# A change to a kernel

A Trainium2 kernel in Tile for eight cores. Each change is traced through the code before it is run; then its result is given, and at the end why.

## The inputs

From the reference program:

~~~python
kernel_name = 'mk_macaron_d1_jaxref_r8_4dd77e'
~~~

The reference program's inputs, by name, type and shape, before any split over the cores:

~~~text
L0_attn_x: bfloat16 [8, 512, 128]
L0_attn_w_q: bfloat16 [128, 128]
L0_attn_w_k: bfloat16 [128, 128]
L0_attn_w_v: bfloat16 [128, 128]
L0_attn_w_o: bfloat16 [128, 128]
L0_attn_rel_emb: bfloat16 [65, 8]
L0_ffn_Wg: bfloat16 [8, 128, 512]
L0_ffn_Wu: bfloat16 [8, 128, 512]
L0_ffn_Wd: bfloat16 [8, 512, 128]
~~~

## The kernel

This version passes the check below.

~~~python
from contextlib import nullcontext
import numpy as np
import ml_dtypes
import concourse.bass as bass
from concourse import mybir
ACT = mybir.ActivationFunctionType
ALU = mybir.AluOpType
BF = mybir.dt.bfloat16
F32 = mybir.dt.float32
I32 = mybir.dt.int32
L, C, H, D, E, F = 512, 128, 16, 8, 8, 512
NB = L // 128
HL = L // 2
def input_shard_spec():
    return {"L0_attn_x": (("core_a", "core_b", "hbm"), None, None)}
def _bf(a):
    return np.ascontiguousarray(a).astype(ml_dtypes.bfloat16)
def _consts():
    p = np.arange(128)
    d, j4, c4, h16 = p % 8, (p // 8) % 4, p // 32, p // 8
    inv = 1.0 / 10000.0 ** (np.arange(0, D, 2) / D)
    iv = inv[d // 2]
    angk = np.arange(L)[None, :] * iv[(p // 4) % 8][:, None]
    trigk = np.stack([np.cos(angk), np.sin(angk)], 1)
    qc = np.arange(128)
    pos = 16 * (qc // 4)[None, :] + 4 * c4[:, None] + (qc % 4)[None, :]
    angq = pos * iv[:, None]
    trigq = np.stack([np.cos(angq), np.sin(angq)], 1)
    trig = np.concatenate([trigq.reshape(128, 256), trigk.reshape(128, 1024)], 1)
    m4 = (j4[:, None] == np.arange(4)[None, :]) * 1.0
    sel = np.zeros((128, 4, 32))
    for c in range(4):
        for q in range(4):
            for dd in range(8):
                sel[32 * c + 8 * q + dd, c, dd] = 1.0
    p36 = np.zeros((128, 128))
    for i in range(4):
        for dd in range(8):
            p36[32 * i + dd, 8 * i + dd] = 1.0
        p36[32 * i + 8, 32 + i] = 1.0
    k, cc, bb, q4 = np.ogrid[0:128, 0:4, 0:8, 0:4]
    caus = (16 * bb + 4 * cc + q4 >= k) * 1.0
    a1 = np.zeros((128, 64))
    for j in range(32):
        a1[32 - j, j] += 1.0
        a1[0, j] -= 1.0
        a1[j + 1, 32 + j] += 1.0
        a1[0, 32 + j] -= 1.0
    same_d = d[:, None] == d[None, :]
    repq = np.stack([same_d & (c4[:, None] == c4[None, :]) & (j4[:, None] == j) for j in range(4)], 1) * 1.0
    cb = np.concatenate([sel.reshape(128, 128), p36, a1, repq.reshape(128, 512), caus.reshape(128, 128)], 1)
    return _bf(np.eye(128)), _bf(cb), m4.astype(np.float32), trig.astype(np.float32)
def kernel(tc, ins, outs):
    nc = tc.nc
    PE, DVE, SC, GP, SP = nc.tensor, nc.vector, nc.scalar, nc.gpsimd, nc.sync
    id_np, cb_np, cf_np, trig_np = _consts()
    id_d = nc.inline_tensor(id_np, name="cst_id")
    cb_d = nc.inline_tensor(cb_np, name="cst_bf")
    cf_d = nc.inline_tensor(cf_np, name="cst_f32")
    trig_d = nc.inline_tensor(trig_np, name="cst_trig")
    x_d = ins["L0_attn_x"]
    out_d = outs[0]
    WR = 272
    d_r = nc.dram_tensor("scr_r", [128 * WR], BF)
    d_t = nc.dram_tensor("scr_t", [128 * 1280], BF)
    d_j = nc.dram_tensor("scr_j", [256], BF)
    with tc.sbuf_pool(name="cst", bufs=1) as cst, tc.sbuf_pool(name="wrk", bufs=1) as wrk, tc.sbuf_pool(name="rot", bufs=3) as rot, tc.psum_pool(name="ps", bufs=1) as ps:
        x0 = cst.tile([128, NB, C], BF, name="x0")
        ident = cst.tile([128, 128], BF, name="ident")
        wg = cst.tile([128, E, F], BF, name="wg")
        wu = cst.tile([128, E, F], BF, name="wu")
        wd = cst.tile([128, E, 4, C], BF, name="wd")
        cb = cst.tile([128, cb_np.shape[1]], BF, name="cb")
        m4 = cst.tile([128, 4], F32, name="m4")
        trig = cst.tile([128, 1280], F32, name="trig")
        wqkvo = cst.tile([128, 4, C], BF, name="wqkvo")
        rel = cst.tile([33, D], BF, name="rel")
        rel0 = cst.tile([128, D], BF, name="rel0")
        zero = cst.tile([128, 1280], BF, name="zero")
        mhalf = cst.tile([128, 2], F32, name="mhalf")
        junk = cst.tile([128, 2], F32, name="junk")
        GP.memset(mhalf[:], -0.5)
        GP.memset(junk[:], 1.0)
        GP.tensor_tensor(junk[:, 0:1], junk[:, 0:1], mhalf[:, 0:1], ALU.pow)
        for hf in range(2):
            SP.dma_start(out=x0[:, 2 * hf:2 * hf + 2], in_=x_d[0, hf * HL:(hf + 1) * HL].rearrange("(p s) c -> p s c", s=2))
        SC.dma_start(out=ident[:], in_=id_d[:, :])
        def ld(eng, t, nm, e0, e1):
            if nm == "Wd":
                eng.dma_start(out=t[:, e0:e1], in_=ins["L0_ffn_Wd"][e0:e1].rearrange("e (p j) c -> p e j c", j=4))
            else:
                eng.dma_start(out=t[:, e0:e1], in_=ins["L0_ffn_" + nm][e0:e1].rearrange("e p f -> p e f"))
        ld(SP, wg, "Wg", 0, 1)
        ld(SC, wu, "Wu", 0, 1)
        ld(SC, wd, "Wd", 0, 1)
        ld(SP, wu, "Wu", 1, 2)
        for e0, e1 in ((1, 2), (2, 4), (4, 6), (6, 8)):
            ld(SP, wg, "Wg", e0, e1)
            if e0 > 1:
                ld(SP, wu, "Wu", e0, e1)
            ld(SP, wd, "Wd", e0, e1)
        SP.dma_start(out=rel[:], in_=ins["L0_attn_rel_emb"][0:33, :])
        for i, n in enumerate("qkvo"):
            SP.dma_start(out=wqkvo[:, i, :], in_=ins[f"L0_attn_w_{n}"][:, :])
        SP.dma_start(out=cb[:], in_=cb_d[:, :])
        SP.dma_start(out=m4[:], in_=cf_d[:, :])
        SP.dma_start(out=rel0[:], in_=ins["L0_attn_rel_emb"][0:1, :].to_broadcast([128, D]))
        SP.dma_start(out=trig[:], in_=trig_d[:, :])
        sel = cb[:, 0:128].rearrange("p (c r) -> p c r", c=4)
        p36, a1 = cb[:, 128:164], cb[:, 256:320]
        repq = cb[:, 320:832].rearrange("p (g m) -> p g m", g=4)
        caus = cb[:, 832:960].rearrange("p (c q) -> p c q", c=4)
        trigq = trig[:, 0:256].rearrange("p (t q) -> p t q", t=2)
        trigk = trig[:, 256:1280].rearrange("p (t l) -> p t l", t=2)
        wT = cst.tile([128, 6, C], BF, name="wT")
        rw = cst.tile([128, WR], BF, name="rw")
        tw = cst.tile([128, 1280], BF, name="tw")
        vs = cst.tile([128, NB, H, 32], BF, name="vs")
        warm = cst.tile([128, 8], F32, name="warm")
        DVE.memset(warm[:], 0.0)
        idle = cst.tile([128, 512], BF, name="idle")
        DVE.memset(idle[:], 0.0)
        SC.activation(warm[:], warm[:], ACT.Silu)
        def s_tile(nm):
            return ps.tile([128, 2, 512], F32, name=nm, tag="s", bufs=3)
        def y_tile(nm, tag, shape=(128, 512)):
            return ps.tile(list(shape), F32, name=nm, tag=tag, bufs=1)
        def ln_stats(xs, hf, nm, eng=DVE):
            st = wrk.tile([128, 2, 6], F32, name=f"st{nm}")
            mv = wrk.tile([128, 2, 2], F32, name=f"mv{nm}")
            hv = wrk.tile([128, 2], F32, name=f"hv{nm}")
            rs = wrk.tile([128, 2], F32, name=f"rs{nm}")
            xh = wrk.tile([128, 2, C], BF, name=f"xh{nm}")
            for b in range(2):
                DVE.bn_stats(out=st[:, b], in_=xs[:, 2 * hf + b])
            for b in range(2):
                DVE.bn_aggr(out=mv[:, b], in_=st[:, b])
            last[nm] = eng.tensor_scalar(hv[:], mv[:, :, 1], 1e-5, None, ALU.add)
            GP.tensor_tensor(rs[:], hv[:], mhalf[:], ALU.pow)
            for b in range(2):
                eng.tensor_scalar(xh[:, b], xs[:, 2 * hf + b], mv[:, b, 0:1], rs[:, b:b + 1], ALU.subtract, ALU.mult)
            return xh
        def ln_transpose(xh, tp, xT, token_order):
            for b in range(2):
                PE.transpose(tp[:, b * 128:(b + 1) * 128], xh[:, b], ident[:])
            if token_order:
                return DVE.tensor_copy(xT.rearrange("c (p s) -> c s p", s=2), tp[:, 0:HL].rearrange("c (s p) -> c s p", s=2))
            return DVE.tensor_copy(xT, tp[:, 0:HL])
        def keep_clock(t, n):
            for _ in range(n):
                PE.matmul(t, lhsT=idle[:, 0:128], rhs=idle[:, 0:t.shape[-1]], start=True, stop=True, skip_group_check=True)
        chains = []
        last = {}
        def tick():
            for g in list(chains):
                if next(g, "end") == "end":
                    chains.remove(g)
        def drain():
            while chains:
                tick()
        def ffn_stream(xT, y, nm, depth=2):
            pend = []
            started = [False, False]
            left = [E * 4 * 2] * 2
            def down(depth):
                if len(pend) <= depth:
                    return
                h, e, js, hs = pend.pop(0)
                for jj, j in enumerate(js):
                    for hi, hf in enumerate(hs):
                        for b in range(2):
                            left[hf] -= 1
                            col = (jj * len(hs) + hi) * HL + b * 128
                            PE.matmul(y[hf][:, b * 128:(b + 1) * 128], lhsT=h[:, col:col + 128], rhs=wd[:, e, j], start=not started[hf], stop=left[hf] < 2, skip_group_check=True)
                            started[hf] = True
            def step(e, js, hs, alt=False):
                p = s_tile("p" + nm)
                for w, t in ((wg, 0), (wu, 1)):
                    for jj, j in enumerate(js):
                        n = len(hs) * HL
                        PE.matmul(p[:, t, jj * n:(jj + 1) * n], lhsT=w[:, e, j:512:4], rhs=xT[:, hs[0] * HL:hs[0] * HL + n], start=jj == 0, stop=True, skip_group_check=True)
                s = rot.tile([128, 512], BF, name="s" + nm, tag="fs", bufs=6)
                h = rot.tile([128, 512], BF, name="h" + nm, tag="fh", bufs=7)
                w = slice(0, len(js) * len(hs) * HL)
                SC.activation(s[:, w], p[:, 0, w], ACT.Silu)
                if alt:
                    u = rot.tile([128, 512], BF, name="u" + nm, tag="fu", bufs=4)
                    SC.copy(out=u[:, w], in_=p[:, 1, w])
                    GP.tensor_tensor(h[:, w], u[:, w], s[:, w], ALU.mult)
                else:
                    DVE.tensor_tensor(h[:, w], p[:, 1, w], s[:, w], ALU.mult)
                pend.append((h, e, js, hs))
                down(depth)
            def flush(keep=0):
                while len(pend) > keep:
                    down(keep)
            return step, flush
        def prep_weights(aux):
            wps = aux[:, 128:384].bitcast(BF).rearrange("p (w c) -> p w c", w=4)
            for i in range(4):
                PE.transpose(wps[:, i], wqkvo[:, i], ident[:])
            DVE.tensor_scalar(wT[:, 0], wps[:, 0], float(D) ** -0.5, None, ALU.mult)
            DVE.tensor_copy(wT[:, 2].rearrange("p (r g) -> p g r", g=4), wps[:, 1].rearrange("p (g r) -> p g r", g=4))
            DVE.tensor_copy(wT[:, 4:6], wps[:, 2:4])
            yield
            for k, g in ((0, 1), (2, 4)):
                src = wT[:, k].rearrange("p (a t g) -> p a t g", t=2, g=g)
                dst = wT[:, k + 1].rearrange("p (a t g) -> p a t g", t=2, g=g)
                GP.tensor_scalar(dst[:, :, 0], src[:, :, 1], -1.0, None, ALU.mult)
                GP.tensor_copy(dst[:, :, 1], src[:, :, 0])
            GP.memset(zero[:], 0.0)
            SP.dma_start(out=d_r[:].rearrange("(p f) -> p f", p=128), in_=zero[:, 0:WR])
            SP.dma_start(out=d_t[:].rearrange("(p f) -> p f", p=128), in_=zero[:])
            GP.memset(vs[:], 0.0)
            GP.memset(vs[:, :, :, D:D + 1], 1.0)
            yield
            relrep = wrk.tile([33, 16, D], BF, name="relrep")
            GP.tensor_copy(relrep[:], rel[:].unsqueeze(1).to_broadcast([33, 16, D]))
            PE.matmul(aux[:, 384:416], lhsT=relrep[:].rearrange("p a b -> p (a b)"), rhs=a1[0:33, 32:64], start=True, stop=True)
            PE.matmul(aux[0:32, 416:424], lhsT=a1[0:33, 0:32], rhs=rel[:], start=True, stop=True)
            xr = wrk.tile([128, 32], BF, name="xr")
            DVE.tensor_copy(xr[:], aux[:, 384:416])
            xj = wrk.tile([32, D], BF, name="xj")
            DVE.tensor_copy(xj[:], aux[0:32, 416:424])
            SP.dma_start(out=d_j[:].rearrange("(j d) -> j d", d=D), in_=xj[:])
            SP.dma_start(out=bass.AP(d_r, 113, [[8 * WR + 1, 16], [WR, 8], [1, 32]]), in_=xr[:])
            SP.dma_start(out=bass.AP(d_t, 0, [[1288, 128], [1, 256]]), in_=bass.AP(d_j, 0, [[0, 128], [1, 256]]))
            SP.dma_start(out=rw[:], in_=d_r[:].rearrange("(p f) -> p f", p=128))
            SP.dma_start(out=tw[:], in_=d_t[:].rearrange("(p f) -> p f", p=128))
            yield
        qbd = [cst.tile([128, 4, 4, 64], BF, name=f"qbd{i}") for i in range(2)]
        qb4 = [cst.tile([128, 4, 4, 64], BF, name=f"qb4{i}") for i in range(2)]
        ktr = cst.tile([128, 4, L], BF, name="ktr")
        x1 = cst.tile([128, NB, C], F32, name="x1")
        x2 = cst.tile([128, NB, C], F32, name="x2")
        xTa = [cst.tile([128, HL], BF, name=f"xTa{i}") for i in range(2)]
        xTc = cst.tile([128, L], BF, name="xTc")
        def prep_attn(hf, tpb, pvb, pkb=None):
            t0 = hf * HL
            with tc.high_priority():
                xh = ln_stats(x1, hf, f"n{hf}", DVE if hf else GP)
            for _ in range(1 if hf else 7):
                yield
            def idle(n):
                for _ in range(0 if hf else n):
                    yield
            with tc.high_priority():
                ln_transpose(xh, tpb(), xTa[hf][:], True)
            yield
            xT = xTa[hf]
            def values(pv):
                for b in range(2):
                    PE.matmul(pv[:, b * 128:(b + 1) * 128], lhsT=xT[:, b * 128:(b + 1) * 128], rhs=wT[:, 4], start=b == 0, stop=True, skip_group_check=True)
                for b in range(2):
                    with tc.issue_after(last[hf].ins):
                        last[hf] = DVE.tensor_tensor(vs[:, 2 * hf + b, :, 0:D], pv[:, b * 128:(b + 1) * 128].rearrange("p (h d) -> p h d", d=D), rel0[:].unsqueeze(1).to_broadcast([128, H, D]), ALU.add)
            xc = xT[:].rearrange("p (n c q) -> p c n q", c=4, q=4)
            pq = s_tile("pq")
            pk = pkb if hf else pq[:, 1]
            for t in range(2):
                for g in range(4):
                    for c in range(4):
                        PE.matmul(pq[32 * c:32 * c + 32, 0, (t * 4 + g) * 64:(t * 4 + g + 1) * 64], lhsT=wT[:, t, 32 * g:32 * g + 32], rhs=xc[:, c], start=t == 0 and g == 0, stop=True, skip_group_check=True)
            for t in range(2):
                PE.matmul(pk[:, t * HL:(t + 1) * HL], lhsT=wT[:, 2 + t], rhs=xT[:], start=t == 0, stop=True, skip_group_check=True)
            if hf:
                yield
            kr = rot.tile([128, 2, HL], F32, name="kr", tag="kr", bufs=2)
            SC.copy(out=kr[:], in_=pk.rearrange("p (t l) -> p t l", t=2))
            kT = rot.tile([128, HL], BF, name="kT", tag="kT", bufs=2)
            GP.tensor_tensor(kr[:], kr[:], trigk[:, :, t0:t0 + HL], ALU.mult)
            GP.tensor_tensor(kT[:], kr[:, 0], kr[:, 1], ALU.add)
            for c in range(4):
                SP.dma_start(out=ktr[32 * c:32 * c + 32, :, t0:t0 + HL], in_=kT[:])
            urgent = tc.high_priority
            with urgent():
                tq = rot.tile([128, 2, 4, 64], F32, name="tq", tag="tk", bufs=2)
                for t in range(2):
                    DVE.tensor_tensor(tq[:, t], pq[:, 0, t * 256:(t + 1) * 256].rearrange("p (g q) -> p g q", g=4), trigq[:, t, hf * 64:hf * 64 + 64].unsqueeze(1).to_broadcast([128, 4, 64]), ALU.mult)
                qc = rot.tile([128, 4, 64], BF, name="qc", tag="qc", bufs=2)
                DVE.tensor_tensor(qc[:], tq[:, 0], tq[:, 1], ALU.add)
                for j in range(4):
                    last[hf] = DVE.tensor_scalar(qbd[hf][:, j], qc[:], m4[:, j:j + 1], None, ALU.mult)
            yield
            yield from idle(2)
            pb = s_tile("pb")
            for j in range(4):
                PE.matmul(pb[:, j // 2, (j % 2) * 256:(j % 2 + 1) * 256], lhsT=repq[:, j], rhs=qc[:].rearrange("p g q -> p (g q)"), start=j % 2 == 0, stop=True, skip_group_check=True)
            if hf:
                values(pk)
            with urgent(), tc.issue_after(last[hf].ins):
                DVE.tensor_tensor(
                    qb4[hf][:].rearrange("p j g (n q) -> p (j g n) q", q=4),
                    pb[:].rearrange("p a (m q) -> p (a m) q", q=4),
                    m4[:].unsqueeze(1).to_broadcast([128, 256, 4]),
                    ALU.mult,
                )
            yield
            if not hf:
                values(pvb())
            yield
        def block_cols(qb, kb):
            return range(8) if kb == qb else (range(2) if kb == qb - 1 else ())
        def scores(qb, kb, St=None, between=lambda: None):
            St = St or [s_tile("S"), s_tile("S")]
            score_sums(qb, kb, St)
            return exps(St, between)
        def exps(St, between):
            pt = rot.tile([128, 4, H, 32], BF, name="pt", tag="pt", bufs=6)
            for pr in range(2):
                pc = pt[:, 2 * pr:2 * pr + 2]
                SC.activation(pc.rearrange("p c h q -> p c (h q)"), St[pr][:], ACT.Exp)
                if pr == 0:
                    between()
            return pt
        def mask(qb, pt, prs=(0, 1)):
            for pr in prs:
                pc = pt[:, 2 * pr:2 * pr + 2]
                (DVE if pr or qb % 2 else GP).tensor_tensor(pc, pc, caus[:, 2 * pr:2 * pr + 2].unsqueeze(2).to_broadcast([128, 2, H, 32]), ALU.mult)
        def score_sums(qb, kb, St):
            hf, w = qb // 2, (qb % 2) * 32
            bs = block_cols(qb, kb)
            Sv = [St[c // 2][:, c % 2].rearrange("p (g j q) -> p g j q", g=4, j=4) for c in range(4)]
            for g in range(4):
                for c in range(4):
                    r = slice(32 * c, 32 * c + 32)
                    PE.matmul(Sv[c][:, g], lhsT=ktr[r, g, kb * 128:kb * 128 + 128], rhs=qbd[hf][r, :, g, w:w + 32], start=g == 0, stop=g == 3 and not bs, skip_group_check=True)
            for b in bs:
                c0 = (144 if kb == qb else 16) - 16 * b
                for c in range(4):
                    r = slice(32 * c, 32 * c + 32)
                    PE.matmul(Sv[c][:, :, :, 4 * b:4 * b + 4], lhsT=rw[r, c0:c0 + 128], rhs=qb4[hf][r, :, :, w + 4 * b:w + 4 * b + 4].rearrange("p j g q -> p g j q"), start=False, stop=b == bs[-1], skip_group_check=True)
        class Query:
            def __init__(self, qb, ctx=None, rb=None):
                self.qb = qb
                self.ctx = y_tile("ctx", "c", (128, 4, 128)) if ctx is None else ctx
                self.rb = rb
                self.rstart = [True] * 4
            def values(self, kb, pt):
                ctx = self.ctx
                for g in range(4):
                    for i in range(4):
                        h = 4 * g + i
                        PE.matmul(ctx[32 * i:32 * i + 32, g].rearrange("p (b c q) -> p c b q", c=4, q=4), lhsT=vs[:, kb, h], rhs=pt[:, :, h].rearrange("p c (b q) -> p c b q", q=4), start=kb == 0 and g == 0, stop=False, skip_group_check=True)
            def relative(self, kb, pt):
                qb = self.qb
                bs = block_cols(qb, kb)
                if bs and self.rb is None:
                    self.rb = y_tile("rb", "r", (128, 8, H, 4))
                for m in range(len(bs) * 4):
                    b, c = m // 4, m % 4
                    t0 = (4 * m + (0 if kb == qb else 128)) * D
                    PE.matmul(self.rb[32 * c:32 * c + 32, b], lhsT=tw[:, t0:t0 + 32], rhs=pt[:, c, :, 4 * b:4 * b + 4], start=self.rstart[c], stop=kb == qb, skip_group_check=True)
                    self.rstart[c] = False
            def finish(self):
                qb, ctx, rb = self.qb, self.ctx, self.rb
                mm = rot.tile([128, 8, H, 4], BF, name="mm", tag="mm", bufs=2)
                urgent = tc.high_priority if qb < 2 else nullcontext
                with urgent():
                    self.diag = DVE.tensor_tensor(mm[:].rearrange("p b h q -> p (b h) q"), rb[:].rearrange("p b h q -> p (b h) q"), m4[:].unsqueeze(1).to_broadcast([128, 128, 4]), ALU.mult)
                yield
                for c in range(4):
                    for i in range(4):
                        PE.matmul(
                            ctx[32 * i:32 * i + 32].rearrange("p g (b c q) -> p g b c q", c=4, q=4)[:, :, :, c, :],
                            lhsT=sel[:, c],
                            rhs=mm[:].rearrange("p b (g i) q -> p i g b q", i=4)[:, i],
                            start=False, stop=c == 3, skip_group_check=True,
                        )
                cs = rot.tile([128, 512], BF, name="cs", tag="cs", bufs=3)
                with urgent():
                    self.evicted = DVE.tensor_copy(cs[:], ctx[:].rearrange("p g q -> p (g q)"))
                done[qb] = cs
        done = {}
        safe = cst.tile([128, 2, 8, 4], BF, name="safe")
        verdict = cst.tile([1, 1], I32, name="verdict")
        yo = [cst.tile([128, HL + 16 * (1 - hf)], BF, name=f"yo{hf}") for hf in range(2)]
        GP.memset(yo[0][:, HL:], 0.0)
        countf = cst.tile([1, 1], F32, name="countf")
        ones = cst.tile([128, 1], BF, name="ones")
        DVE.memset(ones[:], 1.0)
        def project(hf, la=None, tp=None):
            def idle(n):
                for _ in range(n if hf else 0):
                    yield
            guard = la is None
            if guard:
                la = ps.tile([128, 512], F32, name="la", tag="r", bufs=1)
            lv = la[:, 0:288].rearrange("p (k g m) -> p k g m", k=2, g=4)
            for k in range(2):
                for g in range(4):
                    PE.matmul(lv[:, k, g], lhsT=done[2 * hf + k][:, 128 * g:128 * g + 128], rhs=p36, start=k == 0 and g == 0, stop=True, skip_group_check=True)
            with tc.high_priority():
                rl = rot.tile([128, 8, 4], F32, name="rl", tag="rl", bufs=2)
                DVE.reciprocal(rl[:], la[:, 0:288].rearrange("p (k m) -> p k m", m=36)[:, :, 32:36])
                cn = rot.tile([128, 2, C], BF, name="cn", tag="cn", bufs=2)
                DVE.tensor_tensor(cn[:].rearrange("p k (g i d) -> p (k g) i d", g=4, i=4), la[:, 0:288].rearrange("p (k m) -> p k m", m=36)[:, :, 0:32].rearrange("p k (i d) -> p k i d", i=4), rl[:].unsqueeze(3).to_broadcast([128, 8, 4, D]), ALU.mult)
            if guard:
                low = rot.tile([128, 8, 4], F32, name="low", tag="low", bufs=2)
                DVE.tensor_scalar(low[:], rl[:], 1e-25, None, ALU.is_ge)
                DVE.scalar_tensor_tensor(safe[:, hf], rl[:], 1e25, low[:], ALU.is_le, ALU.mult)
            yield
            yield from idle(2)
            lt = la[:, 288:416].bitcast(BF)
            for k in range(2):
                PE.transpose(lt[:, 128 * k:128 * k + 128], cn[:, k], ident[:])
            ct = rot.tile([128, 2, 128], BF, name="ct", tag="ct", bufs=2)
            with tc.high_priority():
                DVE.tensor_copy(ct[:].rearrange("p s j -> p j s"), lt.rearrange("p (j s) -> p j s", s=2))
            yield
            yield from idle(1)
            for s2 in range(2):
                PE.matmul(la[:, s2 * C:(s2 + 1) * C], lhsT=ct[:, s2], rhs=wT[:, 5], start=s2 == 0, stop=True, skip_group_check=True)
            with tc.high_priority():
                DVE.tensor_tensor(x2[:, 2 * hf:2 * hf + 2].rearrange("p s c -> p (s c)"), la[:, 0:2 * C], x1[:, 2 * hf:2 * hf + 2].rearrange("p s c -> p (s c)"), ALU.add)
            with tc.high_priority():
                xh = ln_stats(x2, hf, f"c{hf}")
            yield
            if hf and guard:
                PE.matmul(la[0:1, 416:480], lhsT=ones[:], rhs=safe[:].rearrange("p a b c -> p (a b c)"), start=False, stop=True, skip_group_check=True)
                DVE.tensor_reduce(out=countf[:], in_=la[0:1, 416:480], op=ALU.add, axis=mybir.AxisListType.X)
                DVE.tensor_scalar(yo[0][0:1, HL:HL + 1], countf[:], 64.0 * 128, None, ALU.is_ge)
            for _ in range(2 + 3 * hf):
                yield
            if guard:
                tp = ps.tile([128, 512], BF, name="tpc", tag="s" if hf == 0 else "r", bufs=3 if hf == 0 else 1)
            with tc.high_priority():
                ln_transpose(xh, tp, xTc[:, hf * HL:(hf + 1) * HL], False)
        def attention_with_max():
            T0, T1, T2 = [s_tile("X") for _ in range(3)]
            tr = T2[:].rearrange("p a m -> p (a m)").bitcast(BF).rearrange("p (m k) -> p m k", k=128)
            bias = wrk.tile([128, 4, 32], F32, name="xbias")
            DVE.tensor_scalar(bias[:], caus, -1.0, 1e30, ALU.add, ALU.mult)
            for qb in range(NB):
                top = wrk.tile([128, 16], F32, name="xtop")
                for kb in range(qb + 1):
                    score_sums(qb, kb, [T0, T1])
                    for pr, t in enumerate((T0, T1)):
                        sb = rot.tile([128, 2, 512], BF, name="xsb", tag="xsb", bufs=2)
                        masked_sums(sb, t, bias, pr, kb == qb)
                        for c in range(2):
                            for m in range(4):
                                PE.transpose(tr[:, (2 * pr + c) * 4 + m], sb[:, c, m * 128:(m + 1) * 128], ident[:])
                    new = top if kb == 0 else wrk.tile([128, 16], F32, name="xnew")
                    DVE.tensor_reduce(out=new[:], in_=tr, op=ALU.max, axis=mybir.AxisListType.X)
                    if kb:
                        DVE.tensor_tensor(top[:], top[:], new[:], ALU.max)
                neg = wrk.tile([128, 16, 128], BF, name="xneg")
                DVE.tensor_scalar(neg[:], top[:].unsqueeze(2).to_broadcast([128, 16, 128]), -1.0, None, ALU.mult)
                Q = Query(qb, T2[:, 0].rearrange("p (g q) -> p g q", g=4), T2[:, 1].rearrange("p (b h q) -> p b h q", b=8, q=4))
                for kb in range(qb + 1):
                    score_sums(qb, kb, [T0, T1])
                    pt = rot.tile([128, 4, H, 32], BF, name="pt", tag="pt", bufs=6)
                    for pr, t in enumerate((T0, T1)):
                        for c in range(2):
                            for m in range(4):
                                PE.matmul(t[:, c, m * 128:(m + 1) * 128], lhsT=neg[:, (2 * pr + c) * 4 + m], rhs=ident[:], start=False, stop=m == 3, skip_group_check=True)
                        src = t
                        if kb == qb:
                            src = rot.tile([128, 2, 512], F32, name="xsf", tag="xsf", bufs=2)
                            masked_sums(src, t, bias, pr, True)
                        SC.activation(pt[:, 2 * pr:2 * pr + 2].rearrange("p c h q -> p c (h q)"), src[:], ACT.Exp)
                    Q.values(kb, pt)
                    Q.relative(kb, pt)
                for _ in Q.finish():
                    pass
                if qb % 2:
                    for _ in project(qb // 2, T2[:, 0], T2[:, 1].bitcast(BF)):
                        pass
        def masked_sums(out, t, bias, pr, diag):
            if diag:
                DVE.tensor_tensor(out[:].rearrange("p c (h q) -> p c h q", q=32), t[:].rearrange("p c (h q) -> p c h q", q=32), bias[:, 2 * pr:2 * pr + 2].unsqueeze(2).to_broadcast([128, 2, H, 32]), ALU.add)
            else:
                DVE.tensor_copy(out[:], t[:])
        def collect(hf, yo):
            every = cst.tile([128, 8, yo.shape[1]], BF, name=f"every{hf}")
            with tc.collective(replica_groups=[list(range(8))], shared_outs=[every[:]], sems=1) as cc:
                (recv,) = cc.sems
                cc.remote_dma_broadcast_einops(every[:], yo[:], remote_sem=recv, repeat="R p f -> S p R f")
                cc.wait_inc(recv, 16, acquire=[every[:]])
            for i in range(2):
                eng = (SP, SC if hf else SP)[i]
                eng.dma_start(out=out_d[4 * i:4 * i + 4, hf * HL:(hf + 1) * HL].rearrange("r (p s) c -> p r (s c)", s=2), in_=every[:, 4 * i:4 * i + 4, 0:HL])
            return every
        with tc.manual_schedule(engines={mybir.EngineType.Activation, mybir.EngineType.PE}):
            xT1 = cst.tile([128, L], BF, name="xT1")
            keep_clock(s_tile("warmup")[:, 0], 9)
            with tc.high_priority():
                xh = ln_stats(x0, 0, "a0")
                tp = ps.tile([128, 512], BF, name="tp1", tag="s", bufs=3)
                ln_transpose(xh, tp, xT1[:, 0:HL], False)
            aux = y_tile("aux", "r")
            y = [y_tile("y10", "c"), None]
            step, flush = ffn_stream(xT1, y, "a", 3)
            def evict(hf, dst, src):
                DVE.scalar_tensor_tensor(dst, y[hf][:, 0:HL], 0.5, src[:, 2 * hf:2 * hf + 2].rearrange("p b c -> p (b c)"), ALU.mult, ALU.add)
            def evict1(hf):
                evict(hf, x1[:, 2 * hf:2 * hf + 2].rearrange("p b c -> p (b c)"), x0)
            seq = [(e, j) for e in range(8) for j in range(0, 4, 2)]
            for n, (e, j) in enumerate(seq):
                if n == 11:
                    chains.append(prep_weights(aux))
                step(e, [j, j + 1], [0])
                tick()
                if n == 1:
                    with tc.issue_after(last["a0"].ins):
                        xh = ln_stats(x0, 1, "a1", GP)
                if n == 7:
                    ln_transpose(xh, aux[:, 0:128].bitcast(BF), xT1[:, HL:L], False)
            y[1] = y_tile("y11", "r")
            for n, (e, j) in enumerate(seq):
                step(e, [j, j + 1], [1], alt=n in (0, 7, 10, 12))
                if n == 2:
                    evict1(0)
                    chains.append(prep_attn(0, lambda: y[0][:, HL:512].bitcast(BF), lambda: y[0][:, 0:HL]))
                if n >= 2:
                    tick()
            drain()
            units = [(0, 0), (1, 0), (1, 1), (2, 0), (2, 1), (3, 0), (3, 1), (2, 2), (3, 2), (3, 3)]
            qs, T, pts = {}, {}, []
            def S(n, fill=0, **k):
                St = [s_tile("S"), s_tile("S")]
                keep_clock(St[0][:, 0], fill)
                pts.append(scores(*units[n], St, **k))
                if units[n][0] == units[n][1] and n != 2:
                    mask(units[n][0], pts[n])
            def CV(n):
                qb, kb = units[n]
                if kb == 0:
                    qs[qb] = Query(qb)
                qs[qb].values(kb, pts[n])
            def CR(n):
                qb, kb = units[n]
                qs[qb].relative(kb, pts[n])
                if kb == qb:
                    T[qb] = qs[qb].finish()
                    next(T[qb])
            def CC(n):
                CV(n)
                CR(n)
            def adv(g):
                next(g, None)
            def fill(qb, n):
                for _ in range(n):
                    PE.matmul(qs[qb].ctx[:].rearrange("p g q -> p (g q)"), lhsT=idle[:, 0:128], rhs=idle[:], start=False, stop=False, skip_group_check=True)
            flush(1)
            S(0)
            flush()
            with tc.high_priority():
                evict1(1)
            yb = y[1]
            P = prep_attn(1, lambda: yb[:, HL:512].bitcast(BF), None, yb[:])
            adv(P)
            keep_clock(yb[:, HL:512], 4)
            S(1)
            keep_clock(yb[:, HL:512], 3)
            adv(P)
            St = [s_tile("S"), s_tile("S")]
            score_sums(*units[2], St)
            adv(P)
            pts.append(exps(St, lambda: adv(P)))
            CV(0)
            adv(P)
            S(3)
            CR(0)
            fill(0, 1)
            with tc.issue_after(qs[0].diag.ins):
                mask(1, pts[2], (0,))
            S(4)
            adv(T[0])
            with tc.issue_after(qs[0].evicted.ins):
                mask(1, pts[2], (1,))
            S(5)
            adv(P)
            CC(1)
            fill(1, 1)
            CC(2)
            S(6)
            adv(T[1])
            J = project(0)
            adv(J)
            S(7)
            CV(3)
            fill(2, 1)
            CV(4)
            adv(J)
            S(8)
            adv(J)
            fill(2, 1)
            CR(4)
            CR(7)
            S(9)
            CV(7)
            adv(J)
            adv(J)
            adv(J)
            step, flush = ffn_stream(xTc, y, "b", 4)
            for hf in range(2):
                if hf == 1:
                    drain()
                    y[1] = y_tile("y21", "r")
                for n, (e, j) in enumerate(seq):
                    for js in ([[j, j + 1]] if hf == 0 or n < 15 else [[j], [j + 1]]):
                        step(e, js, [hf], alt=hf == 0 and n in (3, 5, 7, 9))
                    if hf == 0 and n == 0:
                        adv(T[2])
                    if hf == 0 and n == 1:
                        CV(5)
                        CV(6)
                        CC(8)
                    if hf == 0 and n == 2:
                        CC(9)
                    if hf == 0 and n == 3:
                        adv(T[3])
                        y[0] = y_tile("y20", "c")
                        chains.append(project(1))
                    if hf or n > 4:
                        tick()
                    if hf == 1 and n == 5:
                        evict(0, yo[0][:, 0:HL], x2)
                        every = collect(0, yo[0])
                        DVE.tensor_reduce(out=verdict[:], in_=every[0:1, :, HL:HL + 1].rearrange("p r o -> p (r o)"), op=ALU.min, axis=mybir.AxisListType.X)
            flush()
            evict(1, yo[1][:], x2)
        collect(1, yo[1])
        all_safe = nc.values_load(verdict[:], skip_runtime_bounds_check_because="a 0/1 flag", min_val=0, max_val=1)
        with tc.If(all_safe < 1):
            attention_with_max()
            for hf in range(2):
                y[hf] = y_tile(f"y3{hf}", "cr"[hf])
            step, flush = ffn_stream(xTc, y, "d")
            for hf in range(2):
                for e, j in seq:
                    step(e, [j, j + 1], [hf])
            flush()
            for hf in range(2):
                evict(hf, yo[hf][:, 0:HL], x2)
                collect(hf, yo[hf])
~~~

## The check

Each version is built for the chip and then run in the instruction-level simulator with its race detector on. The run must end, and the outputs must be finite and agree with the reference within bounds. A version can fail by a data race, a semaphore race, a deadlock, NaN or inf, wrong values, a read of memory that it has not written, or a refusal by the build. The simulator fills memory that was never written with NaN and refuses most reads of bytes that still belong to an earlier tile. Tile gives a tile its slot at its first write; tiles of one tag take their slots in the order in which the code first writes them, while other ready work may be reordered; a deadlock over slots is found when the kernel is built.

## Change 1, to the kernel above

~~~diff
--- before.py
+++ after.py
@@ -578,18 +578,19 @@
             S(6)
             adv(T[1])
             J = project(0)
+            S(7)
             adv(J)
-            S(7)
             CV(3)
             fill(2, 1)
-            CV(4)
             adv(J)
             S(8)
+            CV(4)
             adv(J)
             fill(2, 1)
             CR(4)
             CR(7)
             S(9)
+            fill(2, 1)
             CV(7)
             adv(J)
             adv(J)
@@ -610,11 +611,11 @@
                         CC(8)
                     if hf == 0 and n == 2:
                         CC(9)
-                    if hf == 0 and n == 3:
+                    if hf == 0 and n == 4:
                         adv(T[3])
                         y[0] = y_tile("y20", "c")
                         chains.append(project(1))
-                    if hf or n > 4:
+                    if hf or n > 5:
                         tick()
                     if hf == 1 and n == 5:
                         evict(0, yo[0][:, 0:HL], x2)
~~~

### Trace

1. The diff, hunk by hunk.
 - First hunk: `S(7)` moves ahead of the first `adv(J)`. It touches PSUM tag "s" (3 slots of 2 banks), SBUF tag "pt" (6 slots), and the order against `la` (tag "r", one bank).
 - First hunk: `CV(4)` moves behind `S(8)`. It touches `ctx` of query 2 (tag "c", one bank) and `pts[4]`.
 - First hunk: a `fill(2, 1)` is added between `S(9)` and `CV(7)`, one matmul into the same `ctx`.
 - Second hunk: `adv(T[3])`, `y[0] = y_tile("y20", "c")` and `chains.append(project(1))` move from n == 3 to n == 4 of the second FFN.
 - Second hunk: the tick guard becomes `n > 5`.

2. `S(7)` earlier. Units 7 = (2,2) reads `ktr` columns 256 to 383 and `qbd[1]`, written by `prep_attn(1)`. That generator is advanced six times before `CC(1)`, so all its writes precede. The pt slot for `pts[7]` follows `pts[1]`, whose last readers are in `CC(1)`, before. Does `la` suffer? `la` needs the "r" slot of query 1's `rb`, read by `mm` in `next(T[1])` inside `CC(2)`; that is earlier too. `J` is still advanced six times: three before `CR(4)` and three at the end. The third reads `la` for the last time (`x2`), before `CR(4)` first writes query 2's `rb` in that slot. This closes.

3. `CV(4)` after `S(8)`. `S(8)` takes a seventh later pt tile: `pts[8]` follows `pts[2]`, read last in `CC(2)`. `S(9)` follows `pts[3]`, whose only reader is `CV(3)` (block_cols(2,0) is empty, and no CR(3) exists). `CV(4)` reads `pts[4]`, whose slot is not claimed by any of these. `CV(4)` still precedes `CR(4)`, and adding into `ctx` does not depend on which unit comes first once `CV(3)` has started it.

4. Added `fill(2, 1)`. `lhsT=idle[:, 0:128]` and `rhs=idle[:]` are zeros written by `DVE.memset(idle[:], 0.0)`. With `start=False` it adds zero where bits are set. `CV(3)` writes all four quadrants (`32 * i`) and all four 128-column groups, so every column has its bit set, and the finish of query 2 (`adv(T[2])`) comes later. The Trainium skill's PSUM page says matmuls start and complete in program order, so no neighbour is overtaken. This closes.

5. Second hunk: when is `y[0]` first used by the second FFN? The call is `ffn_stream(xTc, y, "b", 4)`. `step` ends with `pend.append((h, e, js, hs))` and `down(depth)`, and `down` returns if `len(pend) <= depth`. For hf == 0 each n makes one step. Counts after the append: n = 0 gives 1, n = 1 gives 2, n = 2 gives 3, n = 3 gives 4 (returns), n = 4 gives 5, so one entry is popped.
 Inside the loop `step(e, js, [hf], ...)` stands before the `if hf == 0 and n == 4` block. Previously the block ran after step 3, just ahead of this pop. Now the pop at n = 4 runs first.

6. What is `y[0]` at that pop? The list `y = [y_tile("y10", "c"), None]` has had only `y[1]` reassigned, so `y[0]` is still the tile "y10". The pop issues four matmuls (two j, two b) writing `y[0][:, b * 128:(b + 1) * 128]`, that is, y10.

7. Is y10 still alive? Tag "c" has bufs=1. After y10 come ctx of queries 0, 1, 2 and 3, then y20. Query 0's ctx is first written by `CV(0)`, far earlier on PE. A tile's release depends on all its accessors, and y10 now has accessors at n = 4 of the second FFN. So `CV(0)` needs the slot that y10 frees only after those matmuls. PE is in `manual_schedule`, so it keeps code order: the late matmuls sit behind `CV(0)`. Each waits for the other.

8. Could reordering escape? Only other engines' work may be reordered, and the two ends of this cycle are both on PE. The late matmuls also need `h` from `xTc`, which derives from `done[0]`, hence from that same ctx; the cycle holds by data as well.

9. Remaining effect of the hunk: even with no cycle, `started[0]` would turn true on y10, and y20 would miss the first block and its start flag. The later tick guard delays `project(1)` by one trip; 10 ticks remain in hf 0 and `drain()` finishes the rest.

10. Weighing: the first hunk closes throughout. The late write to y10 is certain, and is met first as a cycle over the single "c" slot at build; wrong values or a stale-tile access would come only after that. The forecast is a deadlock.

Verdict before the run: it deadlocks (chance of passing: 3 in 100).

### Result

The version deadlocked.

~~~text
concourse.bass_interp.DeadlockException: Deadlock detected!
Tile ctx_973 (needed by I-974, InstMatmult from kernel.py::344) is waiting for a slot of tag 'c' of pool 'ps' (bufs=1); all of that tag's slots are held by y10_208.
If the tiles on a line above must be live at the same time, raise bufs= for their tag or give some of them another tag.
Core 0, ins I-975, InstMatmult from kernel.py::344 deadlocked waiting for instruction I-974, InstMatmult from kernel.py::344 to start in instruction I-975
Core 0, ins I-976, InstMatmult from kernel.py::344 deadlocked waiting for instruction I-974, InstMatmult from kernel.py::344 to start in instruction I-976
Core 0, ins I-978, InstMatmult from kernel.py::344 deadlocked waiting for instruction I-974, InstMatmult from kernels/tile_own_9
~~~

## Trying a fix

Steps 5 to 7 found this: `ctx_973`, needed by matmul I-974, waits for tag 'c' (bufs=1), held by `y10_208`. The message is cut afterwards. The first pop must follow the moved block; depth 5 supplies that and keeps every moved line.

~~~diff
--- before.py
+++ after.py
@@ -596,5 +596,5 @@
             adv(J)
             adv(J)
-            step, flush = ffn_stream(xTc, y, "b", 4)
+            step, flush = ffn_stream(xTc, y, "b", 5)
             for hf in range(2):
                 if hf == 1:
~~~

At n == 4 five entries are pending and `down` returns; the first pop comes at n == 5, after `adv(T[3])` and `y20`. At most six `h` tiles are pending against seven "fh" slots. In hf 1 the last entry of hf 0 pops at n == 4, before `evict(0, ...)` at n == 5. `drain()` still completes `project(1)` before `y21`. The remaining risk is a race or slot fault that the build deadlock hid, which looks small. Chance of passing: 92 in 100.

The patched version passed the check.

The run confirms that the deadlock is gone; the patched version was not run on a chip. The patch cures the fault for the check: the first pop now meets y20. No moved line is given up, but the `pend` queue now carries one more entry, so each `h` tile is held a step longer. Setting `y[0]` after `adv(T[3])` but ahead of `step` at n == 4 would be another place.

## Why change 1 failed

The rule in Tile is that a tag's slot passes on only after every accessor of the older tile. The deadlock comes from that rule together with the order of the two ends: the late matmuls into y10 stand behind `CV(0)`, which needs y10's slot, both in PE's code order, which `manual_schedule` keeps, and by data, through `h`, `xTc` and `done[0]`.

Before the change, the block at n == 3 stood between the append of the fourth entry, where depth 4 still returned, and the first pop at n == 4.

On a chip. The build stops while the instructions are being ordered, so no program exists and nothing reaches a chip.

The trace in hindsight. The forecast was right, by the real cause. Steps 5 to 7 decided it, and they hold.

Step 3 is false in "a seventh later pt tile": with bufs=6, `pts[8]` is the ninth tile and the sixth after `pts[2]`. Its conclusion, that it follows `pts[2]`, stands.

Other counts hold: six advances of P, six of J, ten ticks for n = 6 to 15.

The second fault named in step 9, y20 missing its first block and start flag, is absent from the patched version, where the first pop meets y20. The passing run also has the moved `S(7)`, the moved `CV(4)` and the added `fill(2, 1)`, so the check accepts them together; no run tested one of them alone.

To carry over. When a delayed queue writes through a list entry that is reassigned inside the loop, recount at which trip the first pop happens and whether the reassignment precedes it. A pop ahead of the reassignment still uses the old tile and extends its life. Where a tile of the same tag written in between needs that slot, this can close a cycle.
